# A change to a kernel

A Trainium2 kernel in Tile for eight cores. Each change is traced through the code before it is run; then its result is given, and at the end why.

## The inputs

From the reference program:

~~~python
kernel_name = 'mk_prb_d1_jaxref_r8_53a8ca'
_drawn_inputs = setup_float32
def setup_float32(seed: int=0):
    np.random.seed(seed)
    _w = jnp.asarray
    def _L0_attn_setup():
        import math
        import jax, jax.numpy as jnp
        import numpy as np
        B, T, C, H = (1, 512, 128, 16)
        HD = C // H
        def get_slopes(n):
            def pow2(n):
                start = 2 ** (-2 ** (-(math.log2(n) - 3)))
                return [start * start ** i for i in range(n)]
            if math.log2(n).is_integer():
                return pow2(n)
            cp2 = 2 ** math.floor(math.log2(n))
            return pow2(cp2) + get_slopes(2 * cp2)[0::2][:n - cp2]
        key = jax.random.key(0)
        ks = jax.random.split(key, 5)
        x = jax.random.normal(ks[0], (B, T, C), dtype=jnp.float32)
        mk = lambda k: 0.02 * jax.random.normal(k, (C, C), dtype=jnp.float32)
        return {'x': x, 'Wq': mk(ks[1]), 'bq': jnp.zeros((C,), jnp.float32), 'Wk': mk(ks[2]), 'bk': jnp.zeros((C,), jnp.float32), 'Wv': mk(ks[3]), 'bv': jnp.zeros((C,), jnp.float32), 'Wo': 0.02 / math.sqrt(24) * jax.random.normal(ks[4], (C, C), dtype=jnp.float32), 'bo': jnp.zeros((C,), jnp.float32)}
    _L0_attn_in = _L0_attn_setup()
    def _L0_ffn_setup():
        import jax, jax.numpy as jnp
        import numpy as np
        D_MODEL = 128
        HIDDEN = 512
        NUM_EXPERTS = 8
        TOP_K = 2
        DEPTH = 12
        DEPTH_SCALE = 1.0 / np.sqrt(DEPTH)
        key = jax.random.key(0)
        k_x, k_r, k_g, k_u, k_d = jax.random.split(key, 5)
        s_in = 1.0 / np.sqrt(D_MODEL)
        s_hid = 1.0 / np.sqrt(HIDDEN)
        return {'x': jax.random.normal(k_x, (2, 256, D_MODEL), dtype=jnp.float32), 'Wr': jax.random.normal(k_r, (D_MODEL, NUM_EXPERTS), dtype=jnp.float32) * s_in, 'Wg': jax.random.normal(k_g, (NUM_EXPERTS, D_MODEL, HIDDEN), dtype=jnp.float32) * s_in, 'Wu': jax.random.normal(k_u, (NUM_EXPERTS, D_MODEL, HIDDEN), dtype=jnp.float32) * s_in, 'Wd': jax.random.normal(k_d, (NUM_EXPERTS, HIDDEN, D_MODEL), dtype=jnp.float32) * s_hid}
    _L0_ffn_in = _L0_ffn_setup()
    _d = {'L0_attn_x': _L0_attn_in['x'], 'L0_attn_Wq': _L0_attn_in['Wq'], 'L0_attn_bq': _L0_attn_in['bq'], 'L0_attn_Wk': _L0_attn_in['Wk'], 'L0_attn_bk': _L0_attn_in['bk'], 'L0_attn_Wv': _L0_attn_in['Wv'], 'L0_attn_bv': _L0_attn_in['bv'], 'L0_attn_Wo': _L0_attn_in['Wo'], 'L0_attn_bo': _L0_attn_in['bo'], 'L0_ffn_Wr': _L0_ffn_in['Wr'], 'L0_ffn_Wg': _L0_ffn_in['Wg'], 'L0_ffn_Wu': _L0_ffn_in['Wu'], 'L0_ffn_Wd': _L0_ffn_in['Wd']}
    _x0 = _d['L0_attn_x']
    _d['L0_attn_x'] = jax.random.normal(jax.random.fold_in(jax.random.key(0), 1), (4, 1024, 128), dtype=_x0.dtype)
    del _x0
    return _d
def setup_float32(seed=0):
    import zlib
    import numpy as np
    out = dict(_drawn_inputs(seed))
    spreads = {'L0_attn_bq': (0.0, 0.8),
     'L0_attn_bk': (0.0, 0.8),
     'L0_attn_bv': (0.0, 0.8),
     'L0_attn_bo': (0.0, 0.1)}
    factors = {'L0_attn_Wq': 8.0, 'L0_attn_Wk': 8.0, 'L0_attn_Wv': 8.0, 'L0_attn_Wo': 8.0}
    for name, (base, spread) in spreads.items():
        noise = np.random.default_rng([zlib.crc32(name.encode()), seed]).standard_normal(out[name].shape)
        drawn = base * np.exp(spread * noise) if base else spread * noise
        out[name] = jnp.asarray(drawn.astype(out[name].dtype))
    for name, factor in factors.items():
        out[name] = (out[name] * factor).astype(out[name].dtype)
    return out
def setup_inputs():
    return {k: jnp.asarray(v).astype(jnp.bfloat16) for k, v in setup_float32(0).items()}
~~~

## The kernel

This version passes the check below.

~~~python
import math
import ml_dtypes
import numpy as np
import concourse.bass as bass
from concourse import mybir
BF = mybir.dt.bfloat16
F32 = mybir.dt.float32
U32 = mybir.dt.uint32
AF = mybir.ActivationFunctionType
ALU = mybir.AluOpType
AX = mybir.AxisListType
NH = 16
HD = 8
SC = 1.0 / math.sqrt(8.0)
CAP = 192
HC = CAP // 2
NBF = ml_dtypes.bfloat16
def input_shard_spec():
    return {"L0_attn_x": (("core_a", "core_b"), None, None)}
def _f32cols(a):
    a = np.ascontiguousarray(a.astype(np.float32))
    return a.view(np.uint16).view(NBF)
def _consts():
    slopes = np.array([2.0 ** (-0.5 * (i + 1)) for i in range(NH)], np.float64) * math.sqrt(8.0)
    s_hi = slopes.astype(NBF)
    s_mid = (slopes - s_hi.astype(np.float64)).astype(NBF)
    cc = np.zeros((4, 1024 + 512), NBF)
    k = np.arange(1024)
    q = 2 * np.arange(512)
    for o, v in ((0, k), (1024, q)):
        cc[0, o : o + len(v)] = 1.0
        cc[1, o : o + len(v)] = (v // 8) * 8 - 1024
        cc[2, o : o + len(v)] = v % 8 + 1
        cc[3, o : o + len(v)] = 1.0
    lw = np.zeros((3, 2, 2, 8, 16), NBF)
    for h in range(8):
        for g in range(2):
            a, b = s_hi[8 * g + h], s_mid[8 * g + h]
            lw[0, 1, g, h, 8:10] = 1.0
            lw[1, 1, g, h, 10:12] = 1.0
            lw[2, 1, g, h, 12:14] = 1.0
            lw[2, 0, g, h, 8:12] = np.array([a, b, a, b])
            lw[0:2, 0, g, h, 12] = -a
    hx = np.zeros((128, 8, 128), NBF)
    for h in range(8):
        hx[16 * h : 16 * h + 16, h] = 1.0
    st = np.zeros((128, CAP + 256), NBF)
    st[:, 0:CAP] = np.arange(CAP)[None, :]
    o = CAP
    st[:, o : o + 128] = (np.arange(128)[:, None] < np.arange(128)[None, :]).astype(np.float32)
    st[:, o + 128 : o + 256] = 1.0
    s2 = np.zeros((128, 8 + 8 + 32), np.float32)
    s2[:, 0:8] = np.arange(8)[None, :]
    s2[:, 8:16] = np.arange(8)[None, :] * CAP
    dyn = np.zeros((2, 128, 64 + 4), NBF)
    for hb in range(2):
        p = np.arange(128)[:, None]
        c = np.arange(64)[None, :]
        dyn[hb, :, 0:64] = np.where(p <= 2 * c + hb, 0.0, -30000.0)
        dyn[hb, :, 64:68] = _f32cols(np.tile(np.array([[1.0 - hb, float(hb)]]), (128, 1)))
    return cc, lw, hx, np.eye(128).astype(NBF), st, s2, dyn
def kernel(tc, ins, outs):
    nc = tc.nc
    x = ins["L0_attn_x"]
    out = outs[0]
    cc_np, lw_np, hx_np, id_np, st_np, s2_np, dyn_np = _consts()
    lw_d = nc.inline_tensor(lw_np, name="lw_const")
    hx_d = nc.inline_tensor(hx_np, name="hx_const")
    id_d = nc.inline_tensor(id_np, name="id_const")
    cc_d = nc.inline_tensor(cc_np, name="cc_const")
    st_d = nc.inline_tensor(st_np, name="st_const")
    s2_d = nc.inline_tensor(s2_np, name="s2_const")
    dyn_d = nc.inline_tensor(dyn_np, name="dyn_const")
    ydr = tc.dram_tile([8 * CAP, 128], BF, name="ydr")
    with (
        tc.sbuf_pool(name="cst", bufs=1) as cst,
        tc.sbuf_pool(name="wk", bufs=4) as wk,
        tc.psum_pool(name="ps", bufs=1) as ps,
    ):
        nc.scalar.preload_act_table_set("natural_log_exp_and_others")
        x_sb = cst.tile([128, 2, 4, 128], BF, name="x_sb")
        xv = x[0].rearrange("(a p i) c -> p a i c", a=2, i=4)
        nc.sync.dma_start(out=x_sb[:, 0], in_=xv[:, 0])
        nc.scalar.dma_start(out=x_sb[:, 1], in_=xv[:, 1])
        warm = cst.tile([128, 512], BF, name="warm")
        wk_p = cst.tile([128, 2, 8, 16], BF, name="wk_p")
        wq_p = cst.tile([128, 2, 2, 8, 16], BF, name="wq_p")
        lw = cst.tile([4, 2, 2, 8, 16], BF, name="lw")
        epsb = cst.tile([128, 1], F32, name="epsb")
        va = [cst.tile([128, 4, 16, 10], BF, name=f"va{a}") for a in range(2)]
        ph = [cst.tile([128, 16, 128], BF, name=f"ph{k}") for k in range(2)]
        nc.vector.memset(warm[:], 0.0)
        nc.vector.memset(lw[0:1], 0.0)
        nc.vector.memset(epsb[:], 1e-5)
        nc.vector.memset(wk_p[:], 0.0)
        nc.vector.memset(wq_p[:], 0.0)
        for a in range(2):
            nc.gpsimd.memset(va[a][:, :, :, 8:9], 1.0)
        for k in range(2):
            nc.vector.memset(ph[k][:, :, 0:64], 0.0)
        wps = ps.tile([128, 512], F32, name="wps", tag="gu", bufs=4)
        for _ in range(8):
            nc.tensor.matmul(wps[:], warm[:, 0:128], warm[:], start=True, stop=True)
        wqkv = cst.tile([128, 3, 128], BF, name="wqkv")
        cc = cst.tile([4, cc_np.shape[1]], BF, name="cc")
        ident_t = cst.tile([128, 128], BF, name="ident_t")
        ident = ident_t[:]
        hx = cst.tile([128, 8, 128], BF, name="hx")
        nc.sync.dma_start(out=lw[1:4], in_=lw_d[:, :, :, :, :])
        nc.sync.dma_start(out=cc[:], in_=cc_d[:, :])
        for n, k in enumerate(("bq", "bk")):
            nc.scalar.dma_start(out=lw[0:1, n, :, :, 0:8], in_=ins["L0_attn_" + k][:].rearrange("(o g h d) -> o g h d", o=1, g=2, h=8), allow_slow_non_contiguous=True)
        nc.sync.dma_start(out=ident, in_=id_d[:, :])
        nc.scalar.dma_start(out=wqkv[:, 1, :], in_=ins["L0_attn_Wk"][:, :])
        nc.sync.dma_start(out=wqkv[:, 0, :], in_=ins["L0_attn_Wq"][:, :])
        nc.scalar.dma_start(out=hx[:], in_=hx_d[:, :, :])
        nc.sync.dma_start(out=wqkv[:, 2, :], in_=ins["L0_attn_Wv"][:, :])
        pid = nc.gpsimd.partition_id()
        dyn = cst.tile([128, 68], BF, name="dyn")
        nc.gpsimd.dma_start(out=dyn[:], in_=dyn_d[bass.ds(pid % 2, 1), :, :].rearrange("o p f -> p (o f)"))
        cmask = dyn[:, 0:64]
        sel = dyn[:, 64:68].bitcast(F32)
        st = cst.tile([128, st_np.shape[1]], BF, name="st")
        nc.sync.dma_start(out=st[:], in_=st_d[:, :])
        iota = st[:, 0:CAP]
        tri = st[:, CAP : 128 + CAP]
        ones = st[:, 128 + CAP : 256 + CAP]
        one_row = st[0:1, 128 + CAP : 129 + CAP]
        wr = cst.tile([128, 8], BF, name="wr")
        nc.sync.dma_start(out=wr[:], in_=ins["L0_ffn_Wr"][:, :])
        s2 = cst.tile([128, s2_np.shape[1]], F32, name="s2")
        nc.sync.dma_start(out=s2[:], in_=s2_d[:, :])
        iota8 = s2[:, 0:8]
        ecap = s2[:, 8:16]
        wg = cst.tile([128, 8, 512], BF, name="wg")
        wu = cst.tile([128, 8, 512], BF, name="wu")
        wd = cst.tile([128, 8, 4, 128], BF, name="wd")
        bvr = cst.tile([1, 128], BF, name="bvr")
        nc.sync.dma_start(out=bvr[:], in_=ins["L0_attn_bv"][:].rearrange("(o c) -> o c", o=1))
        xq_res = cst.tile([128, 4, 128], BF, name="xq_res")
        x2 = x[0].rearrange("(t p two) c -> two p t c", two=2, p=128)
        wo = cst.tile([128, 128], BF, name="wo")
        bo = cst.tile([128, 128], BF, name="bo")
        gv = ins["L0_ffn_Wg"][:, :, :].rearrange("e p f -> p e f")
        uv = ins["L0_ffn_Wu"][:, :, :].rearrange("e p f -> p e f")
        dv = ins["L0_ffn_Wd"][:, :, :].rearrange("e (k p) c -> p e k c", p=128)
        for e in range(0, 8, 2):
            nc.sync.dma_start(out=wg[:, e : e + 2, :], in_=gv[:, e : e + 2, :])
            nc.sync.dma_start(out=wu[:, e : e + 2, :], in_=uv[:, e : e + 2, :])
            if e == 0:
                nc.sync.dma_start(out=wo[:], in_=ins["L0_attn_Wo"][:, :])
            for ee in (e, e + 1):
                nc.sync.dma_start(out=wd[:, ee], in_=dv[:, ee])
            if e == 0:
                nc.sync.dma_start(out=bo[:], in_=ins["L0_attn_bo"][:].rearrange("(o c) -> o c", o=1).broadcast_to([128, 128]))
        nc.gpsimd.tensor_copy(wk_p[:, :, :, 0:8], wqkv[:, 1, :].rearrange("p (g h d) -> p g h d", g=2, h=8))
        for par in range(2):
            nc.gpsimd.tensor_scalar_mul(wq_p[:, par, :, :, 0:8], wqkv[:, 0, :].rearrange("p (g h d) -> p g h d", g=2, h=8), sel[:, par : par + 1])
        nc.gpsimd.dma_start(out=xq_res[:], in_=x2[bass.ds(pid % 2, 1)].rearrange("o p t c -> (o p) t c"))
        stats = cst.tile([128, 8, 6], F32, name="stats")
        mv = [cst.tile([128, 4, 2], F32, name=f"mv{a}") for a in range(2)]
        rstd = [cst.tile([128, 4], F32, name=f"rstd{a}") for a in range(2)]
        lnv = [cst.tile([128, 4], F32, name=f"lnv{a}") for a in range(2)]
        xn = cst.tile([128, 8, 128], BF, name="xn")
        xT = [cst.tile([128, 512], BF, name=f"xT{a}") for a in range(2)]
        kT = [cst.tile([128, 2, 512], BF, name=f"kT{a}") for a in range(2)]
        qs = [cst.tile([128, 2, 256], BF, name=f"qs{a}") for a in range(2)]
        qpad = [[cst.tile([128, 8, 128], BF, name=f"qpad{g}_{t}") for t in range(4)] for g in range(2)]
        xq = cst.tile([128, 512], BF, name="xq")
        xq0 = cst.tile([128, 512], BF, name="xq0")
        kps, qps = [], []
        def consts(a):
            kp = [ps.tile([128, 512], F32, name="kp", tag="s", bufs=3) for _ in range(2)]
            kps.append(kp)
            qp = ps.tile([128, 2, 256], F32, name="qp", tag="gu", bufs=4)
            qps.append(qp)
            for g in range(2):
                nc.tensor.matmul(qp[:, g, :], lw[:, 0, g].rearrange("o h d -> o (h d)"), cc[:, 1024 + 256 * a : 1280 + 256 * a], start=(g == 0), stop=False, skip_group_check=True)
            for g in range(2):
                nc.tensor.matmul(kp[g][:], lw[:, 1, g].rearrange("o h d -> o (h d)"), cc[:, 512 * a : 512 * a + 512], start=True, stop=False, skip_group_check=True)
        last_exp = [None]
        def norm(a):
            for i in range(4):
                nc.vector.bn_stats(stats[:, 4 * a + i, :], x_sb[:, a, i, :])
            for i in range(4):
                nc.vector.bn_aggr(mv[a][:, i, :], stats[:, 4 * a + i, :])
            nc.scalar.activation(lnv[a][:], mv[a][:, :, 1], AF.Ln, bias=epsb[:])
            last_exp[0] = nc.scalar.activation(rstd[a][:], lnv[a][:], AF.Exp, scale=-0.5)
        def project(a):
            xT_ps = ps.tile([128, 4, 128], BF, name="xT_ps", tag="o" if a == 0 else "gu", bufs=1 if a == 0 else 4)
            for i in range(4):
                nc.vector.tensor_scalar(xn[:, 4 * a + i, :], x_sb[:, a, i, :], mv[a][:, i, 0:1], rstd[a][:, i : i + 1], ALU.subtract, ALU.mult)
                nc.tensor.transpose(xT_ps[:, i, :], xn[:, 4 * a + i, :], ident)
            nc.vector.tensor_copy(xT[a][:].rearrange("c (p i) -> c i p", i=4), xT_ps[:])
            ev = xT[a][:].rearrange("p (j two) -> p two j", two=2)
            for g in range(2):
                for par in range(2):
                    nc.tensor.matmul(qps[a][:, g, :], wq_p[:, par, g].rearrange("p h d -> p (h d)"), ev[:, par, :], start=False, stop=(par == 1), skip_group_check=True)
            for g in range(2):
                nc.tensor.matmul(kps[a][g][:], wk_p[:, g].rearrange("p h d -> p (h d)"), xT[a][:], start=False, stop=True, skip_group_check=True)
            nc.vector.tensor_copy(qs[a][:], qps[a][:])
            for g in range(2):
                nc.scalar.copy(kT[a][:, g, :], kps[a][g][:])
            vp = ps.tile([128, 4, 128], F32, name="vp", tag="gu", bufs=4)
            for i in range(4):
                nc.tensor.matmul(vp[:, i, :], xT[a][:, 128 * i : 128 * i + 128], wqkv[:, 2, :], start=True, stop=True)
            nc.scalar.copy(va[a][:, :, :, 0:8], vp[:].rearrange("p i (h d) -> p i h d", d=8))
        def pad(eng, g, t):
            q = qs[t // 2][:, g, 128 * (t % 2) : 128 * (t % 2) + 128]
            eng.tensor_tensor(qpad[g][t][:], q.rearrange("p (o q) -> p o q", o=1).broadcast_to([128, 8, 128]), hx[:], ALU.mult)
        norm(0)
        norm(1)
        with tc.issue_after(last_exp[0].ins):
            nc.scalar.preload_act_table_set("exp_and_others")
        consts(0)
        project(0)
        for g in range(2):
            pad(nc.vector, g, 1)
        for g in range(2):
            pad(nc.vector, g, 0)
        consts(1)
        project(1)
        for t in (3, 2):
            for g in range(2):
                pad(nc.gpsimd, g, t)
        def own():
            for a in range(2):
                ev = xT[a][:].rearrange("p (j two) -> p two j", two=2)
                sl = slice(256 * a, 256 * a + 256)
                nc.vector.tensor_scalar_mul(xq0[:, sl], ev[:, 0, :], sel[:, 0:1])
                nc.vector.scalar_tensor_tensor(xq[:, sl], ev[:, 1, :], sel[:, 1:2], xq0[:, sl], ALU.mult, ALU.add)
        bvc = cst.tile([128, 1], F32, name="bvc")
        resid = cst.tile([128, 4, 128], F32, name="resid")
        lg = cst.tile([128, 4, 8], F32, name="lg")
        mx = cst.tile([128, 4, 8], F32, name="mx")
        ix = cst.tile([128, 4, 8], U32, name="ix")
        ixf = cst.tile([128, 4, 2], F32, name="ixf")
        oh = cst.tile([128, 4, 2, 8], F32, name="oh")
        sm = cst.tile([128, 4, 8], BF, name="sm")
        base = cst.tile([128, 4, 8], F32, name="base")
        posm = cst.tile([128, 4, 8], F32, name="posm")
        slot = cst.tile([128, 4, 2], F32, name="slot")
        sidx = cst.tile([128, 4, 2], U32, name="sidx")
        ww = cst.tile([128, 4, 2], F32, name="ww")
        mo = [None] * 4
        xn_own = cst.tile([128, 4, 128], BF, name="xn_own")
        pm = cst.tile([128, 8, 4, CAP], BF, name="pm")
        xg = cst.tile([128, 8, CAP], BF, name="xg")
        yg = cst.tile([128, 4, 2, 128], BF, name="yg")
        ydv = ydr[:].rearrange("(e j p) c -> e p j c", j=2, p=HC)
        def route1():
            lg_ps = ps.tile([128, 4, 8], F32, name="lg_ps", tag="gu", bufs=4)
            for t in range(4):
                nc.tensor.matmul(lg_ps[:, t, :], xq[:, 128 * t : 128 * t + 128], wr[:], start=True, stop=True)
            xo_ps = ps.tile([128, 4, 128], BF, name="xo_ps", tag="gu", bufs=4)
            for t in range(4):
                nc.tensor.transpose(xo_ps[:, t, :], xq[:, 128 * t : 128 * t + 128], ident)
            nc.vector.tensor_copy(lg[:], lg_ps[:])
            for t in range(4):
                nc.vector.max(mx[:, t, :], lg[:, t, :])
            for t in range(4):
                nc.vector.max_index(ix[:, t, :], mx[:, t, :], lg[:, t, :])
            nc.vector.tensor_copy(ixf[:], ix[:, :, 0:2])
            i8b = iota8.rearrange("p (a b e) -> p a b e", a=1, b=1).broadcast_to([128, 4, 2, 8])
            ixb = ixf[:].rearrange("p t (k o) -> p t k o", o=1).broadcast_to([128, 4, 2, 8])
            nc.vector.tensor_tensor(oh[:], i8b, ixb, ALU.is_equal)
            nc.vector.tensor_tensor(sm[:], oh[:, :, 0, :], oh[:, :, 1, :], ALU.add)
            nc.vector.tensor_copy(xn_own[:], xo_ps[:])
        def route2():
            cum = ps.tile([128, 4, 8], F32, name="cum", tag="gu", bufs=4)
            for t in range(4):
                nc.tensor.matmul(cum[:, t, :], tri, sm[:, t, :], start=True, stop=(t == 0))
                for t2 in range(t):
                    nc.tensor.matmul(cum[:, t, :], ones, sm[:, t2, :], start=False, stop=(t2 == t - 1))
            nc.vector.scalar_tensor_tensor(posm[:], sm[:], -1024.0, cum[:], ALU.mult, ALU.add)
            nc.vector.tensor_scalar_add(posm[:], posm[:], 1024.0)
            ecb = ecap.rearrange("p (a e) -> p a e", a=1).broadcast_to([128, 4, 8])
            nc.vector.tensor_tensor(base[:], cum[:], ecb, ALU.add)
        dl = cst.tile([128, 4], F32, name="dl")
        ex = cst.tile([128, 4], F32, name="ex")
        dn = cst.tile([128, 4], F32, name="dn")
        def route4():
            nc.vector.tensor_tensor(dl[:], mx[:, :, 1], mx[:, :, 0], ALU.subtract)
        def route5():
            nc.scalar.activation(ex[:], dl[:], AF.Exp)
        bb = base[:].rearrange("p t (k e) -> p t k e", k=1).broadcast_to([128, 4, 2, 8])
        late = [
            lambda: nc.vector.tensor_tensor(oh[:], oh[:], bb, ALU.mult),
            lambda: nc.vector.tensor_scalar_add(dn[:], ex[:], 1.0),
            lambda: nc.vector.tensor_reduce(slot[:], oh[:], AX.X, ALU.add),
            lambda: nc.vector.reciprocal(dn[:], dn[:]),
            lambda: nc.vector.tensor_scalar_min(slot[:], slot[:], float(8 * CAP - 1)),
            lambda: nc.vector.tensor_scalar_mul(ww[:, :, 0], dn[:], float(0.5 / math.sqrt(12.0))),
            lambda: nc.vector.tensor_copy(sidx[:], slot[:]),
            lambda: nc.vector.tensor_tensor(ww[:, :, 1], ww[:, :, 0], ex[:], ALU.mult),
        ]
        def build(e, t):
            (nc.vector if e < 4 else nc.gpsimd).tensor_scalar(pm[:, e, t, :], iota, posm[:, t, e : e + 1], None, ALU.is_equal)
        gps, yps = {}, {}
        def gather(e):
            gp = ps.tile([128, 2, CAP], F32, name="gp", tag="gu", bufs=4)
            for ee in range(2):
                for t in range(4):
                    nc.tensor.matmul(gp[:, ee, :], xn_own[:, t, :], pm[:, e + ee, t, :], start=(t == 0), stop=(t == 3))
            gps[e] = gp
        def gather2(e):
            nc.vector.tensor_copy(xg[:, e : e + 2, :], gps.pop(e)[:])
        hs, gus, sgs = {}, {}, {}
        def chunk_mm(e, m):
            gu = ps.tile([128, 2, CAP], F32, name="gu", tag="gu", bufs=4)
            nc.tensor.matmul(gu[:, 0, :], wg[:, e, 128 * m : 128 * m + 128], xg[:, e, :], start=True, stop=True)
            nc.tensor.matmul(gu[:, 1, :], wu[:, e, 128 * m : 128 * m + 128], xg[:, e, :], start=True, stop=True)
            gus[(e, m)] = gu
        def chunk_act(e, m):
            gu = gus.pop((e, m))
            th = wk.tile([128, CAP], BF, name="th", tag="th", bufs=4)
            nc.scalar.activation(th[:], gu[:, 0, :], AF.Tanh, scale=0.5)
            sg = wk.tile([128, CAP], BF, name="sg", tag="sg", bufs=4)
            nc.vector.scalar_tensor_tensor(sg[:], th[:], 1.0, gu[:, 0, :], ALU.add, ALU.mult)
            sgs[(e, m)] = (sg, gu)
        def chunk_mul(e, m):
            sg, gu = sgs.pop((e, m))
            hh = wk.tile([128, CAP], BF, name="hh", tag="hh", bufs=10)
            nc.vector.tensor_tensor(hh[:], sg[:], gu[:, 1, :], ALU.mult)
            hs[(e, m)] = hh
        def down(e):
            yp = ps.tile([HC, 2, 128], F32, name="yp", tag="gu", bufs=4)
            for j in range(2):
                for m in range(4):
                    nc.tensor.matmul(yp[:, j, :], hs[(e, m)][:, HC * j : HC * j + HC], wd[:, e, m, :], start=(m == 0), stop=(m == 3))
            yps[e] = yp
        def down2(e):
            yp = yps.pop(e)
            ys = wk.tile([HC, 2, 128], BF, name="ys", tag="ys", bufs=3)
            nc.scalar.copy(ys[:], yp[:])
            nc.sync.dma_start(out=ydv[e], in_=ys[:])
        order = [1, 0, 3, 2]
        last_t = order[-1]
        def fetch():
            for t in order:
                for k in range(2):
                    nc.gpsimd.indirect_dma_start(out=yg[:, t, k, :], out_offset=None, in_=ydr[:, :], in_offset=bass.IndirectOffsetOnAxis(ap=sidx[:, t, k : k + 1], axis=0))
        fs = {}
        evs = [cst.tile([128, 8, 128], BF, name=f"every{t}") for t in range(4)]
        fins = [cst.tile([128, 128], BF, name=f"fin{t}") for t in range(4)]
        ov = out.rearrange("b (t p two) c -> t p b (two c)", two=2, p=128)
        def send(t):
            with tc.collective(replica_groups=[list(range(8))], shared_outs=[evs[t][:]], sems=1) as c:
                (recv,) = c.sems
                c.remote_dma_broadcast_einops(evs[t][:], fins[t][:], remote_sem=recv, repeat="R p f -> S p R f")
                c.wait_inc(recv, 16, acquire=[evs[t][:]])
            nc.sync.dma_start(out=ov[t], in_=evs[t][:].rearrange("p (b two) c -> p b (two c)", two=2))
        ul = []
        for t in order:
            us = [("d", 2 * t, g, hh) for g in range(2) for hh in range(2)] + [("h", 2 * t + 1, g, None) for g in range(2)]
            us += [("f", i, g, hh) for i in range(2 * t) for g in range(2) for hh in range(2)]
            for n, u in enumerate(us):
                ul.append((t, n == 0, n == len(us) - 1) + u)
        cm = cmask.rearrange("p (o c) -> p o c", o=1)
        st_s, st_p, st_o = {}, {}, {}
        def emit_s(n):
            t, first, last, kind, i, g, hh = ul[n]
            s = ps.tile([128, 512], F32, name="s", tag="s", bufs=3)
            st_s[n] = s
            kt = kT[i // 4][:, g, 128 * (i % 4) : 128 * (i % 4) + 128]
            if kind == "h":
                nc.tensor.matmul(s[:], kt, qpad[g][t][:, :, 64:128], start=True, stop=False)
                nc.tensor.matmul(s[:], ident, cm.broadcast_to([128, 8, 64]), start=False, stop=True)
            else:
                if kind == "d":
                    nc.tensor.matmul(s[:].rearrange("p (h q) -> p h q", h=4)[:, :, 0:64], ident, cm.broadcast_to([128, 4, 64]), start=True, stop=False, skip_group_check=True)
                nc.tensor.matmul(s[:], kt, qpad[g][t][:, 4 * hh : 4 * hh + 4, :], start=(kind == "f"), stop=True, skip_group_check=True)
        def emit_exp(n):
            t, first, last, kind, i, g, hh = ul[n]
            s = st_s.pop(n)
            if kind == "h":
                p = ph[(t + g) % 2] if False else ph[t % 2][:, 8 * g : 8 * g + 8, :]
                nc.scalar.activation(p[:, :, 64:128], s[:].rearrange("p (h q) -> p h q", h=8), AF.Exp, scale=SC)
            else:
                p = wk.tile([128, 4, 128], BF, name="p", tag="p", bufs=8)
                nc.scalar.activation(p[:], s[:].rearrange("p (h q) -> p h q", h=4), AF.Exp, scale=SC)
            st_p[n] = p
        def emit_pv(n):
            t, first, last, kind, i, g, hh = ul[n]
            if first:
                st_o[t] = ps.tile([128, 16, 9], F32, name="o", tag="o")
            o = st_o[t]
            p = st_p.pop(n)
            for h in range(8 if kind == "h" else 4):
                hd = 8 * g + h if kind == "h" else 8 * g + 4 * hh + h
                nc.tensor.matmul(o[:, hd, :], p[:, h, :], va[i // 4][:, i % 4, hd, 0:9], start=(first and h == 0), stop=True, skip_group_check=True)
        fin_q = []
        def finish(t):
            o = st_o.pop(t)
            rec = wk.tile([128, 16, 1], F32, name="rec", tag="rec", bufs=2)
            nc.vector.reciprocal(rec[:], o[:, :, 8:9])
            on = wk.tile([128, 16, 8], BF, name="on", tag="on", bufs=2)
            nc.vector.tensor_tensor(on[:], o[:, :, 0:8], rec[:].broadcast_to([128, 16, 8]), ALU.mult)
            box = {}
            def f1():
                oT_ps = ps.tile([128, 128], BF, name="oT_ps", tag="gu", bufs=4)
                nc.tensor.transpose(oT_ps[:], on[:].rearrange("p h d -> p (h d)"), ident)
                oT = wk.tile([128, 128], BF, name="oT", tag="oT", bufs=2)
                nc.vector.tensor_scalar_add(oT[:], oT_ps[:], bvc[:])
                box["oT"] = oT
            def f2():
                f_ps = ps.tile([128, 128], F32, name="f_ps", tag="gu", bufs=4)
                nc.tensor.matmul(f_ps[:], box["oT"][:], wo[:], start=True, stop=True)
                if t != last_t:
                    fs[t] = cst.tile([128, 128], F32, name=f"fs{t}")
                    nc.vector.tensor_tensor(fs[t][:], f_ps[:], resid[:, t, :], ALU.add)
                else:
                    fs[t] = f_ps
            fin_q.extend([f1, f2])
            return f1, f2
        def combine(t):
            a = cst.tile([128, 128], F32, name=f"mo{t}")
            base_t = fs[t][:] if t != last_t else resid[:, t, :]
            nc.vector.scalar_tensor_tensor(a[:], yg[:, t, 0, :], ww[:, t, 0:1], base_t, ALU.mult, ALU.add)
            if t != last_t:
                nc.vector.scalar_tensor_tensor(fins[t][:], yg[:, t, 1, :], ww[:, t, 1:2], a[:], ALU.mult, ALU.add)
                send(t)
            else:
                nc.vector.scalar_tensor_tensor(a[:], yg[:, t, 1, :], ww[:, t, 1:2], a[:], ALU.mult, ALU.add)
                mo[t] = a
        n_units = len(ul)
        FIRST = 13
        slot_of = []
        for c in range(32):
            slot_of.append(FIRST + c)
        by_slot = {}
        def at(n, f):
            by_slot.setdefault(n, []).append(f)
        chunks = {}
        for c in range(32):
            chunks.setdefault(slot_of[c], []).append((c // 4, c % 4))
        for e in range(8):
            at(slot_of[4 * e + 3] + 3, lambda e=e: down(e))
            at(slot_of[4 * e + 3] + 4, lambda e=e: down2(e))
        m_end = slot_of[31] + 4
        at(m_end, fetch)
        for pr in range(1, 4):
            lo, hi = slot_of[8 * (pr - 1)], slot_of[8 * pr] - 6
            items = [(2 * pr + ee, t) for ee in range(2) for t in range(4)]
            if pr >= 2:
                lo, hi = 6, 7
            for q, it in enumerate(items):
                at(lo + q * (hi - lo) // 8, lambda it=it: build(*it))
            at(slot_of[8 * pr] - 5, lambda pr=pr: gather(2 * pr))
            at(slot_of[8 * pr] - 4, lambda pr=pr: gather2(2 * pr))
        combs = order[:-1]
        for q, t in enumerate(combs):
            at(min(n_units - 1, m_end + 18 + 3 * q), lambda t=t: combine(t))
        def misc_pe():
            bvc_ps = ps.tile([128, 1], F32, name="bvc_ps", tag="gu", bufs=4)
            nc.tensor.matmul(bvc_ps[:], bvr[:], one_row, start=True, stop=True)
            nc.vector.tensor_copy(bvc[:], bvc_ps[:])
        for t in range(4):
            nc.gpsimd.tensor_tensor(resid[:, t, :], xq_res[:, t, :], bo[:], ALU.add)
        own()
        at(1, route1)
        at(4, route2)
        at(5, misc_pe)
        for ee in range(2):
            for t in range(4):
                at(4 + (4 * ee + t) // 2, lambda ee=ee, t=t: build(ee, t))
        at(9, lambda: gather(0))
        at(10, lambda: gather2(0))
        at(3, route4)
        at(8, route5)
        for q, f in enumerate(late):
            at(25 + 2 * q, f)
        E = mybir.EngineType
        with tc.manual_schedule(engines={E.PE, E.Activation, E.DVE}):
            pvn = 0
            emit_s(0)
            emit_s(1)
            for n in range(n_units):
                if n + 2 < n_units:
                    emit_s(n + 2)
                while pvn <= n - 2 and not (ul[pvn][1] and pvn > 0 and pvn == n - 2):
                    emit_pv(pvn)
                    if ul[pvn][2]:
                        finish(ul[pvn][0])
                        for q in range(2):
                            at(n + 1 + 2 * q, lambda: fin_q.pop(0)())
                    pvn += 1
                for c in chunks.get(n, []):
                    chunk_mm(*c)
                emit_exp(n)
                for c in chunks.get(n - 1, []):
                    chunk_act(*c)
                for f in by_slot.get(n, []):
                    f()
                for c in chunks.get(n - 1, []):
                    chunk_mul(*c)
            while pvn < n_units:
                emit_pv(pvn)
                pvn += 1
            while fin_q:
                fin_q.pop(0)()
            finish(last_t)
            combine(last_t)
            while fin_q:
                fin_q.pop(0)()
            nc.vector.tensor_tensor(fins[last_t][:], fs[last_t][:], mo[last_t][:], ALU.add)
        send(last_t)
~~~

## The check

Each version is built for the chip and then run in the instruction-level simulator with its race detector on. The run must end, and the outputs must be finite and agree with the reference within bounds. A version can fail by a data race, a semaphore race, a deadlock, NaN or inf, wrong values, a read of memory that it has not written, or a refusal by the build. The simulator fills memory that was never written with NaN and refuses most reads of bytes that still belong to an earlier tile. Tile gives a tile its slot at its first write; tiles of one tag take their slots in the order in which the code first writes them, while other ready work may be reordered; a deadlock over slots is found when the kernel is built. The race detector takes semaphore waits and drains, with what follows from them, as order. Queue order serves between TensorE's matmuls and transposes, except in the row-tile case below; on another engine it does not order a compute instruction's write after an earlier compute instruction's read, whatever the distance. It also counts as data races, when nothing orders them, two engines on one PSUM bank and 32-partition quadrant, reads included; two matmuls from different row tiles of one tiling mode into one bank and quadrant; and two Pool instructions in which different Q7 cores both read or both write the same 16 partitions, the cores being counted from each operand's start partition. A wait on an engine's compute instruction covers its earlier compute instructions. Most reads of SBUF or PSUM bytes last written under another tensor's name are refused, padding included.

## Change 1, to the kernel above

~~~diff
--- before.py
+++ after.py
@@ -99,8 +99,9 @@
         for k in range(2):
             nc.vector.memset(ph[k][:, :, 0:64], 0.0)
         wps = ps.tile([128, 512], F32, name="wps", tag="gu", bufs=4)
-        for _ in range(8):
-            nc.tensor.matmul(wps[:], warm[:, 0:128], warm[:], start=True, stop=True)
+        def keep_warm(k):
+            for _ in range(k):
+                nc.tensor.matmul(wps[:], warm[:, 0:128], warm[:], start=True, stop=True)
         wqkv = cst.tile([128, 3, 128], BF, name="wqkv")
         cc = cst.tile([4, cc_np.shape[1]], BF, name="cc")
         ident_t = cst.tile([128, 128], BF, name="ident_t")
@@ -154,7 +155,7 @@
             if e == 0:
                 nc.sync.dma_start(out=bo[:], in_=ins["L0_attn_bo"][:].rearrange("(o c) -> o c", o=1).broadcast_to([128, 128]))
         nc.gpsimd.tensor_copy(wk_p[:, :, :, 0:8], wqkv[:, 1, :].rearrange("p (g h d) -> p g h d", g=2, h=8))
-        for par in range(2):
+        for par in range(1):
             nc.gpsimd.tensor_scalar_mul(wq_p[:, par, :, :, 0:8], wqkv[:, 0, :].rearrange("p (g h d) -> p g h d", g=2, h=8), sel[:, par : par + 1])
         nc.gpsimd.dma_start(out=xq_res[:], in_=x2[bass.ds(pid % 2, 1)].rearrange("o p t c -> (o p) t c"))
         stats = cst.tile([128, 8, 6], F32, name="stats")
@@ -168,63 +169,56 @@
         qpad = [[cst.tile([128, 8, 128], BF, name=f"qpad{g}_{t}") for t in range(4)] for g in range(2)]
         xq = cst.tile([128, 512], BF, name="xq")
         xq0 = cst.tile([128, 512], BF, name="xq0")
-        kps, qps = [], []
+        kps, qps, xps, vps = {}, {}, {}, {}
         def consts(a):
-            kp = [ps.tile([128, 512], F32, name="kp", tag="s", bufs=3) for _ in range(2)]
-            kps.append(kp)
-            qp = ps.tile([128, 2, 256], F32, name="qp", tag="gu", bufs=4)
-            qps.append(qp)
+            tg = dict(tag="s", bufs=3) if a == 0 else dict(tag="gu", bufs=4)
+            kps[a] = [ps.tile([128, 512], F32, name="kp", **tg) for _ in range(2)]
+            qps[a] = ps.tile([128, 2, 256], F32, name="qp", tag="gu", bufs=4)
             for g in range(2):
-                nc.tensor.matmul(qp[:, g, :], lw[:, 0, g].rearrange("o h d -> o (h d)"), cc[:, 1024 + 256 * a : 1280 + 256 * a], start=(g == 0), stop=False, skip_group_check=True)
+                nc.tensor.matmul(kps[a][g][:], lw[:, 1, g].rearrange("o h d -> o (h d)"), cc[:, 512 * a : 512 * a + 512], start=True, stop=False, skip_group_check=True)
             for g in range(2):
-                nc.tensor.matmul(kp[g][:], lw[:, 1, g].rearrange("o h d -> o (h d)"), cc[:, 512 * a : 512 * a + 512], start=True, stop=False, skip_group_check=True)
-        last_exp = [None]
-        def norm(a):
-            for i in range(4):
+                nc.tensor.matmul(qps[a][:, g, :], lw[:, 0, g].rearrange("o h d -> o (h d)"), cc[:, 1024 + 256 * a : 1280 + 256 * a], start=(g == 0), stop=False, skip_group_check=True)
+        def bn(a, lo, hi):
+            for i in range(lo, hi):
                 nc.vector.bn_stats(stats[:, 4 * a + i, :], x_sb[:, a, i, :])
+        def aggr(a):
             for i in range(4):
                 nc.vector.bn_aggr(mv[a][:, i, :], stats[:, 4 * a + i, :])
+        def rs(a):
             nc.scalar.activation(lnv[a][:], mv[a][:, :, 1], AF.Ln, bias=epsb[:])
-            last_exp[0] = nc.scalar.activation(rstd[a][:], lnv[a][:], AF.Exp, scale=-0.5)
-        def project(a):
-            xT_ps = ps.tile([128, 4, 128], BF, name="xT_ps", tag="o" if a == 0 else "gu", bufs=1 if a == 0 else 4)
+            return nc.scalar.activation(rstd[a][:], lnv[a][:], AF.Exp, scale=-0.5)
+        def scale_x(a):
             for i in range(4):
                 nc.vector.tensor_scalar(xn[:, 4 * a + i, :], x_sb[:, a, i, :], mv[a][:, i, 0:1], rstd[a][:, i : i + 1], ALU.subtract, ALU.mult)
-                nc.tensor.transpose(xT_ps[:, i, :], xn[:, 4 * a + i, :], ident)
-            nc.vector.tensor_copy(xT[a][:].rearrange("c (p i) -> c i p", i=4), xT_ps[:])
+        def flip(a):
+            xps[a] = ps.tile([128, 4, 128], BF, name="xT_ps", tag="o" if a == 0 else "gu", bufs=1 if a == 0 else 4)
+            for i in range(4):
+                nc.tensor.transpose(xps[a][:, i, :], xn[:, 4 * a + i, :], ident)
+        def flip2(a, cp):
+            cp(xT[a][:].rearrange("c (p i) -> c i p", i=4), xps[a][:])
+        def proj_k(a):
+            for g in range(2):
+                nc.tensor.matmul(kps[a][g][:], wk_p[:, g].rearrange("p h d -> p (h d)"), xT[a][:], start=False, stop=True, skip_group_check=True)
+        def proj_q(a):
             ev = xT[a][:].rearrange("p (j two) -> p two j", two=2)
             for g in range(2):
                 for par in range(2):
                     nc.tensor.matmul(qps[a][:, g, :], wq_p[:, par, g].rearrange("p h d -> p (h d)"), ev[:, par, :], start=False, stop=(par == 1), skip_group_check=True)
-            for g in range(2):
-                nc.tensor.matmul(kps[a][g][:], wk_p[:, g].rearrange("p h d -> p (h d)"), xT[a][:], start=False, stop=True, skip_group_check=True)
+        def proj_v(a):
+            vps[a] = ps.tile([128, 4, 128], F32, name="vp", tag="gu", bufs=4)
+            for i in range(4):
+                nc.tensor.matmul(vps[a][:, i, :], xT[a][:, 128 * i : 128 * i + 128], wqkv[:, 2, :], start=True, stop=True)
+        def evac_k(a, g, cp):
+            cp(kT[a][:, g, :], kps[a][g][:])
+        def evac_q(a):
             nc.vector.tensor_copy(qs[a][:], qps[a][:])
-            for g in range(2):
-                nc.scalar.copy(kT[a][:, g, :], kps[a][g][:])
-            vp = ps.tile([128, 4, 128], F32, name="vp", tag="gu", bufs=4)
-            for i in range(4):
-                nc.tensor.matmul(vp[:, i, :], xT[a][:, 128 * i : 128 * i + 128], wqkv[:, 2, :], start=True, stop=True)
-            nc.scalar.copy(va[a][:, :, :, 0:8], vp[:].rearrange("p i (h d) -> p i h d", d=8))
+        def evac_v(a):
+            nc.scalar.copy(va[a][:, :, :, 0:8], vps[a][:].rearrange("p i (h d) -> p i h d", d=8))
         def pad(eng, g, t):
             q = qs[t // 2][:, g, 128 * (t % 2) : 128 * (t % 2) + 128]
             eng.tensor_tensor(qpad[g][t][:], q.rearrange("p (o q) -> p o q", o=1).broadcast_to([128, 8, 128]), hx[:], ALU.mult)
-        norm(0)
-        norm(1)
-        with tc.issue_after(last_exp[0].ins):
-            nc.scalar.preload_act_table_set("exp_and_others")
-        consts(0)
-        project(0)
-        for g in range(2):
-            pad(nc.vector, g, 1)
-        for g in range(2):
-            pad(nc.vector, g, 0)
-        consts(1)
-        project(1)
-        for t in (3, 2):
-            for g in range(2):
-                pad(nc.gpsimd, g, t)
-        def own():
-            for a in range(2):
+        def own(a):
+            if True:
                 ev = xT[a][:].rearrange("p (j two) -> p two j", two=2)
                 sl = slice(256 * a, 256 * a + 256)
                 nc.vector.tensor_scalar_mul(xq0[:, sl], ev[:, 0, :], sel[:, 0:1])
@@ -424,7 +418,7 @@
                 nc.vector.scalar_tensor_tensor(a[:], yg[:, t, 1, :], ww[:, t, 1:2], a[:], ALU.mult, ALU.add)
                 mo[t] = a
         n_units = len(ul)
-        FIRST = 13
+        FIRST = 17
         slot_of = []
         for c in range(32):
             slot_of.append(FIRST + c)
@@ -443,7 +437,7 @@
             lo, hi = slot_of[8 * (pr - 1)], slot_of[8 * pr] - 6
             items = [(2 * pr + ee, t) for ee in range(2) for t in range(4)]
             if pr >= 2:
-                lo, hi = 6, 7
+                lo, hi = 12, 13
             for q, it in enumerate(items):
                 at(lo + q * (hi - lo) // 8, lambda it=it: build(*it))
             at(slot_of[8 * pr] - 5, lambda pr=pr: gather(2 * pr))
@@ -455,24 +449,67 @@
             bvc_ps = ps.tile([128, 1], F32, name="bvc_ps", tag="gu", bufs=4)
             nc.tensor.matmul(bvc_ps[:], bvr[:], one_row, start=True, stop=True)
             nc.vector.tensor_copy(bvc[:], bvc_ps[:])
-        for t in range(4):
+        at(20, lambda: [nc.gpsimd.tensor_tensor(resid[:, t, :], xq_res[:, t, :], bo[:], ALU.add) for t in range(4)])
+        for t in range(0):
             nc.gpsimd.tensor_tensor(resid[:, t, :], xq_res[:, t, :], bo[:], ALU.add)
-        own()
-        at(1, route1)
-        at(4, route2)
-        at(5, misc_pe)
+        act, dve = nc.scalar.copy, nc.vector.tensor_copy
+        at(0, lambda: scale_x(1))
+        at(1, lambda: own(0))
+        at(2, lambda: flip(1))
+        at(3, lambda: flip2(1, dve))
+        at(4, lambda: own(1))
+        at(5, lambda: pad(nc.vector, 0, 0))
+        at(6, route1)
+        at(6, lambda: pad(nc.vector, 1, 0))
+        at(7, lambda: consts(1))
+        at(8, lambda: proj_k(1))
+        at(9, lambda: evac_k(1, 0, act))
+        at(9, route2)
         for ee in range(2):
             for t in range(4):
-                at(4 + (4 * ee + t) // 2, lambda ee=ee, t=t: build(ee, t))
-        at(9, lambda: gather(0))
-        at(10, lambda: gather2(0))
-        at(3, route4)
-        at(8, route5)
+                at(9 + (4 * ee + t) // 2, lambda ee=ee, t=t: build(ee, t))
+        at(9, route4)
+        at(10, lambda: proj_q(1))
+        at(10, lambda: evac_k(1, 1, act))
+        at(11, lambda: evac_q(1))
+        for t in (3, 2):
+            for g in range(2):
+                at(11, lambda t=t, g=g: pad(nc.gpsimd, g, t))
+        at(11, misc_pe)
+        at(12, lambda: proj_v(1))
+        at(13, lambda: evac_v(1))
+        at(13, route5)
+        at(14, lambda: gather(0))
+        at(15, lambda: gather2(0))
         for q, f in enumerate(late):
-            at(25 + 2 * q, f)
+            at(30 + 2 * q, f)
         E = mybir.EngineType
         with tc.manual_schedule(engines={E.PE, E.Activation, E.DVE}):
             pvn = 0
+            keep_warm(8)
+            bn(0, 0, 4)
+            aggr(0)
+            rs(0)
+            consts(0)
+            keep_warm(3)
+            bn(1, 0, 3)
+            scale_x(0)
+            flip(0)
+            flip2(0, act)
+            bn(1, 3, 4)
+            aggr(1)
+            rs(1)
+            nc.scalar.preload_act_table_set("exp_and_others")
+            nc.vector.tensor_scalar_mul(wq_p[:, 1, :, :, 0:8], wqkv[:, 0, :].rearrange("p (g h d) -> p g h d", g=2, h=8), sel[:, 1:2])
+            proj_k(0)
+            evac_k(0, 0, dve)
+            proj_q(0)
+            evac_q(0)
+            evac_k(0, 1, act)
+            proj_v(0)
+            evac_v(0)
+            pad(nc.vector, 0, 1)
+            pad(nc.vector, 1, 1)
             emit_s(0)
             emit_s(1)
             for n in range(n_units):
~~~

### Trace

1. The diff in order.
 - The `wps` warm-up becomes `keep_warm(k)`; tag `gu`, one PSUM bank.
 - Pool scales only `par` 0 of `wq_p`; DVE scales `par` 1 later.
 - `consts/norm/project` are split into pieces; `consts(1)` puts its two `kp` tiles in tag `gu` instead of `s`.
 - `own()` becomes `own(a)`.
 - `FIRST` goes 13 to 17; builds for pairs 2 and 3 move to slot 12.
 - The `resid` add moves into slot 20; the old loop becomes `range(0)`.
 - Second-half set-up moves into slots 0 to 13; routing, `misc_pe`, `gather(0)` and `late` move later.
 - First-half set-up moves inside `manual_schedule`.

2. Unit numbering, needed for all slots. `order = [1, 0, 3, 2]`. For t=1: four "d", two "h", and "f" for i=0,1, which is 2·2·2 = 8; total 14, units 0..13. For t=0: 4+2+0 = 6, units 14..19. For t=3: 4+2+24 = 30, units 20..49. For t=2: 4+2+16 = 22, units 50..71. So `n_units` = 72.

3. Warm-up and tag `gu`. Does the second `keep_warm(3)`, after `consts(0)` has written `qps[0]`, touch a released slot? `wps` keeps its slot until its last accessor, and both calls precede its release. First writes in order are wps, qp0, vp0, xT_ps(1), which fill four slots. Then `lg_ps` at slot 6 takes wps's, `xo_ps` takes qp0's (freed by `evac_q(0)`), `kp` 1a takes vp0's (freed by `evac_v(0)`), and `kp` 1b takes xT_ps's (freed by `flip2(1, dve)` at 3). `qp` 1 takes lg's, whose reader `nc.vector.tensor_copy(lg[:], lg_ps[:])` is written at 6. `cum` at 9 takes xo's, read into `xn_own` at 6. `bvc_ps` at 11, `vp` 1 at 12 and `gp` at 14 draw on the slots of kp 1a, evacuated at 9, kp 1b, evacuated at 10, `cum`, read at 9, and qp1, evacuated at 11. Each release precedes the need in program order, so no cycle over slots appears here.

4. Tag `s`, three banks. kp0a, kp0b and s(0) fill them; s(1) needs kp0a, freed by `evac_k(0, 0, dve)`, and s(2) needs kp0b, freed by `evac_k(0, 1, act)`. Both stand before `emit_s(0)`. Tag `o`: xT_ps(0) is read by `flip2(0, act)`, long before the first `o` tile at `emit_pv(0)`, n=2. Nothing waits in a ring.

5. PSUM accumulation. `qps[a]` has two halves in one bank, with `start=(g == 0)`. The Trainium skill's PSUM page says a starting matmul clears the bits of the bank for its quadrants, so g=1 writes into cleared bits and overwrites, and the later `start=False` matmuls add. Reversing the k and q loops in `consts` alters nothing, since these are separate banks. The kp tiles in `gu` each have their own bank and their own start.

6. `wq_p[:, 1]`: is it written before use? The DVE multiply with `sel[:, 1:2]` precedes `proj_q(0)`; the memset precedes both. Operands are SBUF bf16 with an F32 [128,1] scalar, which is legal on DVE. `proj_q(1)` at 10 is later still.

7. First-half order. `scale_x(0)` reads `mv[0]` and `rstd[0]`, written by `aggr(0)` and `rs(0)`; `flip(0)` follows it; `flip2(0, act)` reads PSUM from ScalarE, which is allowed. `rs(1)` comes after `aggr(1)`, and `bn(1, 0, 3)` plus `bn(1, 3, 4)` cover i=0..3. `preload_act_table_set` follows both Ln/Exp pairs in the fixed ScalarE order.

8. Second half. `scale_x(1)` at 0, `flip(1)` at 2, `flip2(1)` at 3, `own(1)` at 4, `route1` at 6: `xq` is complete by then. `qpad[.][0]` is written at 5 and 6; its first reader, unit 14, is emitted at n=12. `qpad[.][3]` is written at 11, after `evac_q(1)`, which was registered first; unit 20 is emitted at n=18. `kT[1]` is complete at 10. `va[1]` is complete at 13; its reader, unit 20's PV, comes at n=23, since a first unit is held one slot. All are written before they are read.

9. Routing. `route2` at 9 is registered before the builds at 9, so `posm` exists. Builds e=0,1 run at 9..12, `gather(0)` at 14, `gather2(0)` at 15, the first chunk at 17. Pair 1: lo=17, hi=25-6=19, builds at 17 and 18, `gather(2)` at 20. `late` runs 30..44, and `m_end` = 48+4 = 52 holds `down2(7)` first and then `fetch`. Combines land at 70, 71, 71, within 72. These counts agree.

10. `resid`. Who reads it, and when? The reader is in `f2`: `nc.vector.tensor_tensor(fs[t][:], f_ps[:], resid[:, t, :], ALU.add)` for `t != last_t`, with `last_t` = 2. The PV loop emits unit n-2 at trip n. Trips 2 to 15 emit units 0 to 13 one each, as only units 14, 20 and 50 are later firsts. Hence `emit_pv(13)` happens at n=15 and `ul[13][2]` is true, so `finish(1)` runs at n=15. Then `at(n + 1 + 2 * q, ...)` puts f1 at 16 and f2 at 18.

11. The writer is now only `at(20, lambda: [nc.gpsimd.tensor_tensor(resid[:, t, :], ...) for t in range(4)])`; the old loop is `for t in range(0)` and does nothing. So f2 for t=1 at n=18 is written two trips before any instruction writes `resid`. Could the Pool instruction be moved ahead, Pool not being in the manual set? Dependencies come from the order in which accesses are written: the read comes first, so the later Pool write becomes a write-after-read that waits for it. No schedule lets that read see the sum.

12. The other readers for comparison: t=0's last unit 19 is emitted at n=21, with f2 at 24; t=3's f2 is at 54; `combine(2)` is after the loop. Only t=1 is early. `bvc` is needed by f1 at 16 and written at 11, so that move is safe while the `resid` move is not.

13. Weighing. The slots, accumulation and the moved projections hold. One fault remains, and it is certain on every schedule: DVE reads `resid[:, 1, :]`, a `cst` tile that has no earlier write and, under the rule that a tile gets its slot at first write, not even a slot yet. The forecast is a read of never-written memory at trip 18, ahead of any NaN that would reach `fs[1]` and the output.

Verdict before the run: it reads memory that it has not written, or goes out of bounds (chance of passing: 3 in 100).

### Result

The version read memory that it had not written, or went out of bounds.

~~~text
concourse.bass_interp.WorkerFailure: Worker process crashed during simulation: 1 (exit code 1), 2 (exit code 1), 3 (exit code 1), 4 (exit code 1), 5 (exit code 1), 6 (exit code 1), 7 (exit code 1), 8 (exit code 1)
Worker 1 raised RuntimeError: Attempt to read data for sbuf tensor resid_206 (id: 56) accessed memory that's uninitialized
(The other workers' errors are in this exception's `raised`, and on stderr.)
~~~

## Trying a fix

Steps 10 and 11 found this fault. The message's `resid_206` is the tile `resid`, read by `f2` for t=1 at slot 18; its only writer stands at slot 20. The repair must write it before slot 18; slot 17 keeps the change's late placement.

~~~diff
--- before.py
+++ after.py
@@ -450,5 +450,5 @@
             nc.tensor.matmul(bvc_ps[:], bvr[:], one_row, start=True, stop=True)
             nc.vector.tensor_copy(bvc[:], bvc_ps[:])
-        at(20, lambda: [nc.gpsimd.tensor_tensor(resid[:, t, :], xq_res[:, t, :], bo[:], ALU.add) for t in range(4)])
+        at(17, lambda: [nc.gpsimd.tensor_tensor(resid[:, t, :], xq_res[:, t, :], bo[:], ALU.add) for t in range(4)])
         for t in range(0):
             nc.gpsimd.tensor_tensor(resid[:, t, :], xq_res[:, t, :], bo[:], ALU.add)
~~~

All four adds are now written at slot 17, so the DVE read in `f2` at 18 becomes a read after a write and waits for Pool. `xq_res` and `bo` are loaded before the loop. The adds need no PSUM tile and wait for nothing later, so no cycle arises. The remaining risk is a second fault in the moved set-up that the crash hid; a recount of tag `gu` and the slots of `posm`, `bvc` and `va` finds none. Chance of passing: 88 in 100.

The patched version passed the check.

The run confirms that writing `resid` at slot 17 cures the fault in the simulator; the patched version was not run on a chip. The rest of the change stays, and only three slots of the add's delay are given up. "The repair must write it before slot 18" is too strict: an `at(18, ...)` in the same place is registered before `finish(1)` registers `f2`, so it would also come first.

## Why change 1 failed

The rule, from the check, is that a version can fail by a read of memory that it has not written, as it does here with DVE's read of `resid`; a write that the code places after the read cannot supply those bytes. In the first kernel the plain `for t in range(4)` loop ran before the unit loop and protected the same reads.

A chip would be harmed too: by the code, tile 1's residual would be whatever those bytes held, and `fs[1]` goes through `combine(1)` into the output. Not run.

The trace in hindsight. The forecast was right. Steps 10 and 11 decided it, and both hold. Recounted: 72 units, `finish(1)` at 15, the later `f2` calls at 24 and 54, `fetch` at 52 and combines at 70, 71 and 71 all agree with the code. The patched version's pass supports the conclusions of steps 3 to 9 in the simulator, since the patch leaves those lines alone; it does not test each of them singly.

To carry over. When an initialising write moves from before an unrolled schedule into one of its slots, compute the slot of its earliest reader, including readers queued by a finish step, and check that the write is emitted first.
